# A change to a kernel

A Trainium2 kernel in Tile. Each change is traced through the code before it is run; then its result is given, and at the end why.

## The inputs

From the reference program:

~~~python
kernel_name = 'mk_flamingo_gated_d2_seqx_r4_61b352'
~~~

The reference program's inputs, by name, type and shape:

~~~text
x: float32 [4, 512, 512]
ctx_1024: float32 [4, 512, 256]
g_xattn: float32 [2]
g_ffn: float32 [2]
L0_xattn_Wq: float32 [128, 256]
L0_xattn_bq: float32 [128]
L0_xattn_Wk: float32 [128, 256]
L0_xattn_bk: float32 [128]
L0_ffn_pweight: float32 [512, 512, 4]
L0_ffn_nweight: float32 [512, 512, 4]
L0_ffn_exps: float32 [4]
L0_ffn_bexps: float32 [4]
L0_ffn_mask_weight: float32 [4]
L0_ffn_scale: float32 [1]
L0_ffn_pbias: float32 [512, 4]
L0_ffn_nbias: float32 [512, 4]
L0_ffn_biasscale: float32 [1]
L1_xattn_Wq: float32 [512, 2048]
L1_xattn_Wk: float32 [256, 2048]
L1_xattn_Wv: float32 [256, 2048]
L1_xattn_Wo: float32 [2048, 512]
L1_xattn_gq: float32 [128]
L1_xattn_gk: float32 [128]
L1_ffn_topk_idx: int32 [2, 256, 4]
L1_ffn_topk_weight: float32 [2, 256, 4]
L1_ffn_gate_weight: float32 [16, 352, 512]
L1_ffn_up_weight: float32 [16, 352, 512]
L1_ffn_down_weight: float32 [16, 512, 352]
~~~

## The kernel

This version passes the check below. Parts that the changes do not touch are left out, as marked.

~~~python
import heapq
from contextlib import ExitStack
import concourse.bass as bass
import concourse.tile as tile
from concourse import mybir
from concourse.masks import make_identity
from concourse._compat import with_exitstack
F32 = mybir.dt.float32
I32 = mybir.dt.int32
AF = mybir.ActivationFunctionType
ALU = mybir.AluOpType
AX = mybir.AxisListType
P = 128
NB = 4
S = 512
DM = 512
CD = 256
D = 128
H = 16
G = 2
NG = H // G
NE = 16
FF = 352
TOPK = 4
NBITS = 4
NC = S // P
KC = DM // P
CC = CD // P
FCH = [(0, 128), (128, 128), (256, 96)]
NSLOT = 2 * NE - 1
SPILL = 1
TB = 32
NT = P // TB
EPS = 1e-5
STEP = float(2**NBITS - 1)
MAGIC = 12582912.0
SMALL = {}
_at = 0
for _name, _n in (
    ("g_xattn", 2), ("g_ffn", 2), ("exps", NBITS), ("bexps", NBITS), ("mask", NBITS),
    ("scale", 1), ("biasscale", 1), ("bq", 1), ("bk", 1), ("gq", 1), ("gk", 1),
    ("pbias", KC * NBITS), ("nbias", KC * NBITS), ("topw", NC * TOPK),
):
    SMALL[_name] = (_at, _at + _n)
    _at += _n
NSMALL = _at
# ... lines 47 to 66 left out
):
    nc = tc.nc
    const = ctx.enter_context(tc.tile_pool(name="const", bufs=1))
    work = ctx.enter_context(tc.tile_pool(name="work", bufs=2))
    tiny = ctx.enter_context(tc.tile_pool(name="tiny", bufs=8))
    psum = ctx.enter_context(tc.tile_pool(name="psum", bufs=2, space=bass.MemoryType.PSUM))
    dram = ctx.enter_context(tc.tile_pool(name="dram", bufs=1, space=bass.MemoryType.DRAM))
    layer0 = ExitStack()
    pool0 = layer0.enter_context(tc.tile_pool(name="layer0", bufs=2))
    def ps(tag, bufs):
        return psum.tile([P, 512], F32, tag=tag, bufs=bufs, name=tag)
    def ps_a():
        return ps("psA", 3)
    def ps_s():
        return ps("psS", 2)
    def ps_t():
        return ps("psT", 2)
    def ps_o():
        return ps("psO", 1)
    def big():
        return work.tile([P, 4, 512], F32, tag="big", bufs=2, name="big")
    def lnt():
        return work.tile([P, KC, S], F32, tag="lnT", bufs=2, name="lnT")
    def row(tag, bufs):
        return work.tile([P, 512], F32, tag=tag, bufs=bufs, name=tag)
    def col(n, tag, bufs=8):
        return tiny.tile([P, n], F32, tag=tag, bufs=bufs, name=tag)
    x_sb = const.tile([P, NB * NC, DM], F32, name="x_sb")
# ... lines 95 to 98 left out
    def load_ctx(b):
        t = work.tile([P, CC, S], F32, tag="ctx", name="ctx")
        for c in range(CC):
            nc.sync.dma_start(t[:, c, :], ctxT_v[:, c, b * S : (b + 1) * S])
        ctxs[b] = t
    xTs = {}
    def load_x(b):
        nc.sync.dma_start(x_sb[:, b * NC : (b + 1) * NC, :], x_v[:, b * NC : (b + 1) * NC, :])
    wk_v = wk1_d.rearrange("(c p) n -> p c n", p=P)
    wv_v = wv1_d.rearrange("(c p) n -> p c n", p=P)
    GD = G * D
    groups = [(b, g) for b in range(NB) for g in range(NG)]
    wkv_of = {}
    def cols(m):
        g = groups[m][1]
        return slice(g * GD, (g + 1) * GD)
    def load_wkv(m):
        t = work.tile([P, CC, 2, GD], F32, tag="wkv", name="wkv")
        nc.sync.dma_start(t[:, :, 0, :], wk_v[:, :, cols(m)])
        nc.sync.dma_start(t[:, :, 1, :], wv_v[:, :, cols(m)])
        wkv_of[m] = t
    wqk0 = work.tile([P, G, DM], F32, tag="wo", name="wqk0")
# ... lines 121 to 124 left out
    small = const.tile([P, NSMALL], F32, name="small")
    nc.sync.dma_start(small, small_d)
    load_wkv(0)
    load_x(0)
    load_ctx(1)
    topi = const.tile([P, NC * TOPK], I32, name="topi")
    ident = const.tile([P, P], F32, name="ident")
    make_identity(nc, ident)
    ones = const.tile([P, P], F32, name="ones")
    nc.gpsimd.memset(ones, 1.0)
    mhalf = const.tile([P, 16], F32, name="mhalf")
    nc.gpsimd.memset(mhalf, -0.5)
    same = const.tile([P, P], F32, name="same")
    nc.vector.tensor_reduce(
# ... lines 139 to 143 left out
    mine = const.tile([P, G * S // TB], F32, name="mine")
# ... lines 145 to 149 left out
    def sm(name):
        lo, hi = SMALL[name]
        return small[:, lo:hi]
    tg = const.tile([P, 4], F32, name="tg")
    nc.scalar.activation(tg, small[:, 0:4], AF.Tanh)
    gqk = const.tile([P, 1], F32, name="gqk")
    nc.vector.tensor_scalar(gqk, sm("gq"), sm("gk"), -float(D) ** -0.5, ALU.mult, ALU.mult)
    def rsqrt(out, v, n):
        nc.gpsimd.tensor_tensor(out, v, mhalf[:, :n], ALU.pow)
    clock, pending, serial = [0], [], iter(range(1 << 30))
    def later(n, f):
        heapq.heappush(pending, (clock[0] + n, next(serial), f))
    def tick(n=1):
        clock[0] += n
        while pending and pending[0][0] <= clock[0]:
            heapq.heappop(pending)[2]()
    def rows_stats(b):
        stats = {}
        def chunk(c):
            if c == 0:
                stats["mv"] = tiny.tile([P, NC, 2], F32, tag="mv", name="mv")
            st = col(6, "st")
            nc.vector.bn_stats(st, x_sb[:, b * NC + c, :])
            nc.vector.bn_aggr(stats["mv"][:, c, :], st)
            if c == NC - 1:
                ve = col(NC, "ve")
                nc.vector.tensor_scalar(ve, stats["mv"][:, :, 1], EPS, None, ALU.add)
                stats["rs"] = col(NC, "rs")
                rsqrt(stats["rs"], ve, NC)
        return [lambda c=c: chunk(c) for c in range(NC)], stats
    def normalised(b, c, mv, rs):
        xn = row("y", 2)
        nc.vector.tensor_scalar(
            xn, x_sb[:, b * NC + c, :], mv[:, c, 0:1], rs[:, c : c + 1], ALU.subtract, ALU.mult
        )
        return xn
    def turned_rows(b, kept, make):
        pieces, stats = rows_stats(b)
        def chunk(c):
            if c == 0:
                kept[b] = make()
            xn = normalised(b, c, stats["mv"], stats["rs"])
            pt = ps_t()
            def turn():
                for k in range(KC):
                    nc.tensor.transpose(
                        pt[:, k * P : (k + 1) * P], xn[:, k * P : (k + 1) * P], ident
                    )
            later(3, turn)
            later(4, lambda: nc.scalar.copy(
                kept[b][:, :, c * P : (c + 1) * P], pt.rearrange("p (k q) -> p k q", k=KC)
            ))
        return pieces + [lambda c=c: chunk(c) for c in range(NC)]
    def turn_probs(e, tP, c):
        nc.vector.transpose(tP[:, :, c, :], e.rearrange("p (j r) -> p j r", r=TB))
    def move_probs(tP):
        pT = work.tile([P, NT, NC, P], F32, tag="big", bufs=2, name="big")
        for g in range(NT):
            for t in range(NT):
                nc.sync.dma_start(
                    pT[t * TB : (t + 1) * TB, g].rearrange("r j q -> r (j q)"),
                    tP[g * TB : (g + 1) * TB, t * NC : (t + 1) * NC].rearrange("r j c q -> r (j c q)"),
                )
        return pT
    def add_to_x(t, src, gate):
        nc.vector.scalar_tensor_tensor(x_sb[:, t, :], src, gate, x_sb[:, t, :], ALU.mult, ALU.add)
    qk0, es0, at0, gate0 = {}, {}, {}, {}
    def l0_heads(b, a):
        pp = ps_a()
        for c in range(CC):
            nc.tensor.matmul(
                pp, (wq0, wk0)[a][:, c, :], ctxs[b][:, c, :], start=(c == 0), stop=(c == CC - 1)
            )
            tick()
        qk0[b, a] = t = row("qT", 3)
        later(0, lambda: nc.scalar.activation(t, pp, AF.Identity, bias=sm(("bq", "bk")[a])))
# ... lines 226 to 230 left out
        def top():
            nmax = col(1, "nmax")
            nc.vector.tensor_reduce(nmax, sc, AX.X, ALU.max, negate=True)
            es0[b, c] = row("prob", 3)
            nc.scalar.activation(es0[b, c], sc, AF.Exp, bias=nmax, accum_out=den)
        def share():
            rden = col(1, "rden")
            nc.vector.reciprocal(rden, den)
            nc.vector.tensor_scalar(es0[b, c], es0[b, c], rden, None, ALU.mult)
        later(0, top)
        later(2, share)
    def l0_turn(b, c):
        if c == 0:
            at0[b] = big()
        e, pt = es0.pop((b, c)), ps_t()
        for k in range(KC):
            nc.tensor.transpose(pt[:, k * P : (k + 1) * P], e[:, k * P : (k + 1) * P], ident)
        dst = at0[b][:, :, c * P : (c + 1) * P]
        copy = nc.vector.tensor_copy if c % 2 else nc.scalar.copy
        later(0, lambda: copy(dst, pt.rearrange("p (k q) -> p k q", k=KC)))
        tick(0.5)
    def l0_stats(b):
        pieces, stats = rows_stats(b)
        def gates():
            gate0[b] = gr = col(NC, "gr", 3)
            nc.vector.tensor_scalar(gr, stats["rs"], tg[:, 0:1], None, ALU.mult)
            gm = col(NC, "gm", 3)
            nc.vector.scalar_tensor_tensor(gm, stats["mv"][:, :, 0], -1.0, gr, ALU.mult, ALU.mult)
            for c in range(NC):
                x_c = x_sb[:, b * NC + c, :]
                later(c, lambda x_c=x_c, c=c: nc.scalar.activation(
                    x_c, x_c, AF.Identity, bias=gm[:, c : c + 1]
                ))
        return pieces[:-1] + [lambda: (pieces[-1](), later(3, gates))]
    def l0_rows(b, c):
        if c == 0:
            xTs[b] = lnt()
        pt = ps_t()
        for k in range(KC):
            nc.tensor.transpose(
                pt[:, k * P : (k + 1) * P], x_sb[:, b * NC + c, k * P : (k + 1) * P], ident
            )
        later(0, lambda: nc.scalar.copy(
            xTs[b][:, :, c * P : (c + 1) * P], pt.rearrange("p (k q) -> p k q", k=KC)
        ))
        tick(0.5)
    def l0_apply(b, c, amid):
        pp = ps_a()
        for k in range(KC):
            if k == KC // 2:
                amid()
            nc.tensor.matmul(
                pp, xTs[b][:, k, c * P : (c + 1) * P], at0[b][:, k, :], start=(k == 0), stop=(k == KC - 1)
            )
            tick()
        later(1, lambda: add_to_x(b * NC + c, pp, gate0[b][:, c : c + 1]))
    em = const.tile([P, NBITS], F32, name="em")
# ... lines 288 to 290 left out
    nc.vector.tensor_scalar(em, em, sm("scale"), None, ALU.mult)
    w0 = work.tile([P, KC, DM], F32, tag="tP", bufs=2, name="w0")
    pw_v = pw_d.rearrange("(c p) n o -> c p n o", p=P)
    nw_v = nw_d.rearrange("(c p) n o -> c p n o", p=P)
    HB = NBITS // 2
    def load_bits(i):
        c, n = divmod(i, 2)
        pw = pool0.tile([P, HB, DM], F32, tag="pw", name="pw")
        nw = pool0.tile([P, HB, DM], F32, tag="nw", name="nw")
        nc.sync.dma_start(pw, pw_v[c, :, n * HB : (n + 1) * HB, :])
        nc.sync.dma_start(nw, nw_v[c, :, n * HB : (n + 1) * HB, :])
        return pw, nw
    def weigh_bits(i):
        c, n = divmod(i, 2)
        pw, nw = bits[i]
        def add(j):
            bit = n * HB + j
            e = em[:, bit : bit + 1]
            if bit == 0:
                nc.vector.tensor_scalar(w0[:, c, :], pw[:, j, :], e, None, ALU.mult)
            else:
                nc.vector.scalar_tensor_tensor(
                    w0[:, c, :], pw[:, j, :], e, w0[:, c, :], ALU.mult, ALU.add
                )
        def more():
            if i + 2 < 2 * KC:
                bits[i + 2] = load_bits(i + 2)
# ... lines 318 to 324 left out
    def layer0_attention():
# ... lines 326 to 331 left out
        stats = l0_stats(0)
        l0_heads(0, 0)
        l0_heads(0, 1)
        for c in range(NC):
            keys_values(0, [c])
            l0_score(0, c)
            if c > 1:
                l0_rows(0, 2 * c - 4)
                l0_rows(0, 2 * c - 3)
            later(4, stats[c])
            if c > 1:
                l0_turn(0, c - 2)
# ... lines 344 to 351 left out
        for b in range(NB):
            stats = l0_stats(b + 1) if b + 1 < NB else None
            for c in range(NC):
                if c % 2 and 2 * b + (c + 1) // 2 < 2 * KC:
                    weigh_bits(2 * b + (c + 1) // 2)
                if b == 0 and c < 2:
                    keys_values(1, [2 * c, 2 * c + 1])
                if b == 0 and c == 1:
                    load_ctx(2)
                l0_apply(b, c, lambda: l0_score(b + 1, c) if b + 1 < NB else None)
                if b == 1:
                    later(3, lambda: next(bias_on, None))
                if b == NB - 2:
                    later(4, rows0[0][c])
                if b == NB - 1:
                    for f in (rows0[1][c], rows0[0][NC + c]):
                        later(2, f)
                    for j in range(2):
                        later(1 + j, lambda: next(route_on, None))
                    continue
                l0_rows(b + 1, c)
                later(2, stats[c])
                if c > 0:
                    l0_turn(b + 1, c - 1)
            if b + 2 < NB:
                l0_heads(b + 2, 0)
            if b + 1 < NB:
                l0_turn(b + 1, NC - 1)
            if b + 2 < NB:
                l0_heads(b + 2, 1)
                load_ctx(b)
        later(8, load_wq(0))
        load_wo(0)
        load_wo(1)
        first_rows = turned_rows(0, lx1, lnt)
        for b in range(NB - 1):
            for c in range(NC):
                linear(b, turned0[b], [c])
                for j in range(3):
                    later(1 + j, lambda: next(route_on, None))
                later(3, rows0[b + 1][NC + c])
                if b < NB - 2:
                    later(2, rows0[b + 2][c])
                if b == NB - 3:
                    later(4, first_rows[c])
                if b == NB - 2 and c < NC // 2:
                    for j in range(2):
                        later(2 * j, first_rows[NC + 2 * c + j])
        combine_rows(0)
        queries(0, 0)
        queries(0, 1)
        later(8, load_wq(1))
        linear(NB - 1, turned0[NB - 1], [0, 1])
    def bcast(ap, shape):
        return ap.to_broadcast(shape)
    tw = const.tile([P, NC * TOPK], F32, name="tw")
    nc.vector.tensor_scalar(tw, sm("topw"), tg[:, 3:4], 0.5, ALU.mult, ALU.mult)
    posi = const.tile([P, TOPK, NC], I32, name="posi")
    toki = const.tile([P, NC], I32, name="toki")
    rowi = const.tile([P, NSLOT], I32, name="rowi")
    wrow = const.tile([P, KC + len(FCH), NE], I32, name="wrow")
    over = const.tile([P, 1], I32, name="over")
    list_d = dram.tile([NSLOT * P, 1], I32, name="list_d")
    xn_d = dram.tile([S, DM], F32, name="xn_d")
    y_d = dram.tile([NSLOT * P, DM], F32, name="y_d")
    more_d = dram.tile([NSLOT * P, DM], F32, name="more_d")
    def route():
        def small_tile(shape, tag, dtype=F32):
            return pool0.tile(shape, dtype, tag=tag, bufs=1, name=tag)
        CE = [P, NC, NE]
        lower = small_tile([P, P], "lower")
        nc.gpsimd.affine_select(
            lower, ones, [[1, P]], ALU.is_gt, 0.0, base=0, channel_multiplier=-1
        )
        yield
        ei = small_tile([P, NE], "ei", I32)
        nc.gpsimd.iota(ei, [[1, NE]], base=0, channel_multiplier=0)
        ef = small_tile([P, NE], "ef")
        nc.vector.tensor_copy(ef, ei)
        yield
        nc.gpsimd.iota(toki, [[P, NC]], base=0, channel_multiplier=1)
        parti = small_tile([P, 1], "parti", I32)
        nc.gpsimd.iota(parti, [[0, 1]], base=0, channel_multiplier=1)
        partf = small_tile([P, 1], "partf")
        nc.vector.tensor_copy(partf, parti)
        yield
        zero = row("xgT", 1)
        nc.gpsimd.memset(zero, 0.0)
        blank = y_d[(NE + SPILL) * P :, :].rearrange("(s p) d -> p s d", p=P)
        nc.gpsimd.dma_start(blank, zero.unsqueeze(1).broadcast_to([P, NSLOT - NE - SPILL, DM]))
        none = small_tile([P, NSLOT], "none", I32)
        nc.gpsimd.memset(none, 0)
        nc.gpsimd.dma_start(list_d.rearrange("(p b) o -> p (b o)", p=P), none)
        yield
        idx = small_tile([P, NC * TOPK], "idx")
        nc.vector.tensor_copy(idx, topi)
        idx_v = idx.rearrange("p (c k) -> p c k", k=TOPK)
        ef_b = ef.unsqueeze(1).broadcast_to(CE)
        hit = work.tile([P, NT, G, NC, TB], F32, tag="tK", bufs=1, name="hit").rearrange(
# ... lines 451 to 518 left out
        KE = [P, NE, NE]
# ... lines 520 to 534 left out
    def list_rows():
        for k in range(TOPK):
            for c in range(NC):
                nc.gpsimd.indirect_dma_start(
                    out=list_d[:, :],
                    out_offset=bass.IndirectOffsetOnAxis(ap=posi[:, k, c : c + 1], axis=0),
                    in_=toki[:, c : c + 1],
                    in_offset=None,
                )
                yield
        nc.gpsimd.dma_start(rowi, list_d.rearrange("(b p) o -> p (b o)", p=P))
    brow, turned0 = [], {}
    def bias_row():
        db = const.tile([P, KC, NBITS], F32, name="db")
        dbf = db.rearrange("p c n -> p (c n)")
        nc.vector.tensor_tensor(dbf, sm("pbias"), sm("nbias"), ALU.subtract)
        bcol = const.tile([P, KC], F32, name="bcol")
        lo = SMALL["bexps"][0]
        nc.vector.tensor_scalar(bcol, db[:, :, 0], small[:, lo : lo + 1], None, ALU.mult)
        for n in range(1, NBITS):
            nc.vector.scalar_tensor_tensor(
                bcol, db[:, :, n], small[:, lo + n : lo + n + 1], bcol, ALU.mult, ALU.add
            )
        yield
        nc.vector.tensor_scalar(bcol, bcol, -1.0, 1.0, ALU.max, ALU.min)
        nc.vector.tensor_scalar(bcol, bcol, STEP, None, ALU.mult)
        nc.vector.tensor_scalar(bcol, bcol, MAGIC, None, ALU.add)
        nc.vector.tensor_scalar(bcol, bcol, MAGIC, None, ALU.subtract)
        nc.vector.tensor_scalar(bcol, bcol, 1.0 / STEP, sm("biasscale"), ALU.mult, ALU.mult)
        nc.vector.tensor_scalar(bcol, bcol, tg[:, 2:3], None, ALU.mult)
        yield
        pb = ps_o()
        for c in range(KC):
            bb = tiny.tile([P, P], F32, tag="bb", bufs=2, name="bb")
            nc.vector.tensor_scalar(bb, ones, bcol[:, c : c + 1], None, ALU.mult)
            nc.tensor.matmul(pb[:, c * P : (c + 1) * P], bb, ident, start=True, stop=True)
        yield
        brow.append(row("xg", 1))
        nc.vector.tensor_copy(brow[0], pb)
    def linear(b, lx, chunks):
        for c in chunks:
            t = b * NC + c
            nc.gpsimd.tensor_tensor(x_sb[:, t, :], x_sb[:, t, :], brow[0], ALU.add)
            pp = ps_a()
            for k in range(KC):
                nc.tensor.matmul(
                    pp, lx[:, k, c * P : (c + 1) * P], w0[:, k, :], start=(k == 0), stop=(k == KC - 1)
                )
                tick()
            later(1, lambda t=t, pp=pp: add_to_x(t, pp, tg[:, 2:3]))
    lx1 = {}
    wq_v = wq1_d.rearrange("(c p) n -> p c n", p=P)
    wo_v = wo1_d.rearrange("(h p) n -> p h n", p=P)
    wq_of, wo_of = {}, {}
    q_of, lxs_of, halves, rq_of, kn_of, k_of, v_of, o_of = {}, {}, {}, {}, {}, {}, {}, {}
    turned, moved, ends = {}, {}, {}
    n_heads = G * len(groups)
    HS, HK = S // 2, KC // 2
    def load_wq(m):
        w = work.tile([P, KC, GD], F32, tag="wq", bufs=1, name="wq")
        nc.sync.dma_start(w, wq_v[:, :, cols(m)])
        sums = work.tile([P, 3, HK, D], F32, tag="wqs", bufs=1, name="wqs")
        def quarter(h, a):
            return w[:, a * HK : (a + 1) * HK, h * D : (h + 1) * D]
        def combine():
            s1, s2, s4 = (sums[:, j] for j in range(3))
            s3 = quarter(1, 0)
            nc.gpsimd.tensor_tensor(s1, quarter(1, 0), quarter(1, 1), ALU.add)
            nc.gpsimd.tensor_tensor(s2, s1, quarter(0, 0), ALU.subtract)
            nc.gpsimd.tensor_tensor(s3, quarter(0, 0), s3, ALU.subtract)
            nc.gpsimd.tensor_tensor(s4, quarter(0, 1), s2, ALU.subtract)
            wq_of[m] = [quarter(0, 0), quarter(0, 1), s4, quarter(1, 1), s1, s2, s3]
        return combine
    def combine_rows(b):
        t = lx1[b]
        sums = work.tile([P, 3, HK, HS], F32, tag="lxs", bufs=1, name="lxs")
        def quarter(a, c):
            return t[:, a * HK : (a + 1) * HK, c * HS : (c + 1) * HS]
        t2, t3, t4 = (sums[:, j] for j in range(3))
        t1 = quarter(0, 1)
        nc.vector.tensor_tensor(t3, quarter(1, 1), quarter(0, 1), ALU.subtract)
        nc.vector.tensor_tensor(t1, quarter(0, 1), quarter(0, 0), ALU.subtract)
        nc.vector.tensor_tensor(t2, quarter(1, 1), t1, ALU.subtract)
        nc.vector.tensor_tensor(t4, quarter(1, 0), t2, ALU.subtract)
        lxs_of[b] = [quarter(0, 0), quarter(1, 0), quarter(1, 1), t4, t1, t2, t3]
    def load_wo(m):
        g = groups[m][1]
        t = work.tile([P, G, DM], F32, tag="wo", name="wo")
        nc.sync.dma_start(t, wo_v[:, g * G : (g + 1) * G, :])
        wo_of[m] = t
    def keys_values(m, chunks):
        b, wkv = groups[m][0], wkv_of[m]
        if m not in v_of:
            kn_of[m] = work.tile([P, NC, GD], F32, tag="kn", bufs=1, name="kn")
            v_of[m] = work.tile([P, NC, GD], F32, tag="v", bufs=3, name="v")
        kn, v = kn_of[m], v_of[m]
        def copies(c, pp):
            nc.scalar.copy(kn[:, c, :], pp[:, 0:GD])
            nc.scalar.copy(v[:, c, :], pp[:, GD : 2 * GD])
        for c in chunks:
            pp = ps_a()
            for k in range(CC):
                nc.tensor.matmul(
                    pp,
                    ctxs[b][:, k, c * P : (c + 1) * P],
                    wkv[:, k, :, :].rearrange("p a n -> p (a n)"),
                    start=(k == 0),
                    stop=(k == CC - 1),
                )
                tick()
            later(1, lambda c=c, pp=pp: copies(c, pp))
        if chunks[-1] < NC - 1:
            return
        st = {}
        def squares():
            st["kss"] = col(NC * G, "kss")
            sq = work.tile([P, NC, GD], F32, tag="sq", bufs=1, name="ksq")
            def chunk(c):
                for h in range(G):
                    at = slice(h * D, (h + 1) * D)
                    nc.scalar.activation(
                        sq[:, c, at], kn[:, c, at], AF.Square,
                        accum_out=st["kss"][:, c * G + h : c * G + h + 1],
                    )
            for c in range(NC):
                later(c, lambda c=c: chunk(c))
        def scale():
            kss = st["kss"]
            nc.vector.tensor_scalar(kss, kss, 1.0 / D, EPS, ALU.mult, ALU.add)
            rk = col(NC * G, "rk")
            rsqrt(rk, kss, NC * G)
            kn_v = kn.rearrange("p c (h d) -> p c h d", h=G)
            nc.gpsimd.tensor_tensor(
                kn_v, kn_v,
                rk.rearrange("p (c h) -> p c h", h=G).unsqueeze(3).broadcast_to([P, NC, G, D]),
                ALU.mult,
            )
        def turn():
            st["tK"] = work.tile([P, NT, G, NC, TB], F32, tag="tK", bufs=1, name="tK")
            for c in range(NC):
                nc.vector.transpose(
                    st["tK"][:, :, :, c, :].rearrange("p j h q -> p h j q"),
                    kn[:, c, :].rearrange("p (h j r) -> p h j r", h=G, r=TB),
                )
        def put_out():
            st["k_d"] = dram.tile([NT, TB, NT, G * P], F32, tag="k_d", bufs=2, name="k_d")
            nc.scalar.dma_start(
                st["k_d"].rearrange("t r j q -> (t r) (j q)"),
                st["tK"].rearrange("p j h c q -> p (j h c q)"),
            )
        def take_in():
            kT = work.tile([P, NT, G, P], F32, tag="kT", name="kT")
            for j in range(NT):
                nc.scalar.dma_start(
                    kT[j * TB : (j + 1) * TB].rearrange("r t h q -> r t (h q)"),
                    st["k_d"][:, :, j, :].rearrange("t r q -> r t q"),
                )
            k_of[m] = kT
        later(2, squares)
        later(6, scale)
        later(11, turn)
        later(14, put_out)
        later(18, take_in)
    def queries(m, part):
        ws, xs = wq_of[m], lxs_of[groups[m][0]]
        def product(j, out, start):
            for k in range(HK):
                nc.tensor.matmul(
                    out, ws[j][:, k, :], xs[j][:, k, :], start=start and k == 0, stop=k == HK - 1,
                    skip_group_check=True,
                )
                tick(0.5)
        if part == 0:
            px, py = ps_a(), ps_a()
            q_of[m] = q0, q1 = [row("qT", 3) for h in range(G)]
            u = row("u", 1)
            u2, u3 = u[:, 0:HS], u[:, HS:S]
            halves[m] = (px, py, u2, u3)
            def second():
                nc.scalar.copy(u2, px[:, 0:HS])
                nc.vector.tensor_tensor(u2, px[:, HS:S], u2, ALU.add)
            def fourth():
                nc.vector.tensor_tensor(u3, py[:, 0:HS], u2, ALU.add)
                nc.vector.tensor_tensor(q1[:, HS:S], py[:, HS:S], u3, ALU.add)
            product(0, px[:, 0:HS], True)
            product(5, px[:, HS:S], False)
            later(0, second)
            product(6, py[:, 0:HS], True)
            product(4, py[:, HS:S], False)
            later(0, fourth)
            return
        px, py, u2, u3 = halves.pop(m)
        q0, q1 = q_of[m]
        sq = work.tile([P, G, S], F32, tag="sq", bufs=1, name="sq")
        def upper():
            nc.scalar.copy(q0[:, 0:HS], px[:, 0:HS])
            nc.vector.tensor_tensor(q1[:, 0:HS], px[:, HS:S], u3, ALU.add)
        def lower():
            nc.vector.tensor_tensor(q0[:, HS:S], py[:, HS:S], u2, ALU.add)
            for h in (1, 0):
                nc.scalar.activation(sq[:, h, :], q_of[m][h], AF.Square)
            for h in (0, 1):
                nc.scalar.activation(q_of[m][h], q_of[m][h], AF.Identity, scale=gqk)
        product(1, px[:, 0:HS], False)
        product(3, px[:, HS:S], True)
        later(0, upper)
        product(2, py[:, HS:S], False)
        later(0, lower)
        n = G * S // TB
        st = {}
        def part():
            st["part"] = col(n, "part", 2)
            nc.vector.tensor_reduce(
                st["part"], sq.rearrange("p h (j r) -> p (h j) r", r=TB), AX.X, ALU.add,
                apply_transpose=True,
            )
        def total():
            st["pq"] = ps_t()
            nc.tensor.matmul(st["pq"][:, 0:n], same, st["part"], start=True, stop=True)
        def scale():
            own = col(n, "own", 2)
            nc.vector.tensor_tensor(own, st["pq"][:, 0:n], mine, ALU.mult)
            v = col(G * NC, "qss")
            nc.vector.tensor_reduce(v, own.rearrange("p (c a) -> p c a", a=NT), AX.X, ALU.add)
            nc.vector.tensor_scalar(v, v, 1.0 / D, EPS, ALU.mult, ALU.add)
            rq_of[m] = col(G * NC, "rq")
            rsqrt(rq_of[m], v, G * NC)
        later(2, part)
        later(8, total)
        later(9, scale)
    def scores(i, c):
        m, h = divmod(i, G)
        sc = ps_s()
        nc.tensor.matmul(
            sc, q_of[m][h][:, c * P : (c + 1) * P], k_of[m][:, :, h, :], start=True, stop=True
        )
        st = {}
        def top():
            scale = rq_of[m][:, h * NC + c : h * NC + c + 1]
            st["e"] = row("prob", 3)
            st["den"] = col(1, "den")
            e, x, top = st["e"], sc, col(1, "top")
            if i == n_heads - 1:
                e = e.rearrange("p (k t r) -> p k t r", k=NC, r=TB)
                x = sc.rearrange("p (t k r) -> p k t r", t=NT, r=TB)
            nc.vector.tensor_scalar(e, x, scale, 3.0e38, ALU.mult, ALU.min, accum_out=top)
            nc.scalar.activation(
                st["e"], st["e"], AF.Exp, bias=top, scale=-1.0, accum_out=st["den"]
            )
        def share():
            rden = col(1, "rden")
            nc.vector.reciprocal(rden, st["den"])
            nc.gpsimd.tensor_tensor(st["e"], st["e"], rden.broadcast_to([P, S]), ALU.mult)
        def turn():
            if i == n_heads - 1:
                ends[c] = st["e"]
                return
            if c == 0:
                turned[i] = work.tile([P, S // TB, NC, TB], F32, tag="tP", bufs=2, name="tP")
            turn_probs(st["e"], turned[i], c)
            if c == NC - 1:
                moved[i] = move_probs(turned.pop(i))
        tick()
        later(0, top)
        later(2, share)
        later(4, turn)
    def values(i):
        m, h = divmod(i, G)
        if h == 0:
            o_of[m] = work.tile([P, G, S], F32, tag="oT", name="oT")
        v, oT, pT = v_of[m], o_of[m], moved.pop(i)
        po = ps_o()
        for k in range(NC):
            nc.tensor.matmul(
                po, v[:, k, h * D : (h + 1) * D], pT[:, :, k, :], start=(k == 0), stop=(k == NC - 1)
            )
            tick()
        def copy():
            nc.scalar.copy(
                oT[:, h, :].rearrange("p (c g r) -> p c g r", c=NC, r=TB),
                po.rearrange("p (g c r) -> p c g r", c=NC, r=TB),
            )
        later(0, copy)
    def end_turn(c):
        if c == 0:
            ends["pT"] = big()
        e, pt = ends.pop(c), ps_t()
        for k in range(NC):
            nc.tensor.transpose(pt[:, k * P : (k + 1) * P], e[:, k * P : (k + 1) * P], ident)
        tick(0.5)
        dst = ends["pT"][:, :, c * P : (c + 1) * P]
        copy = nc.scalar.copy if c % 2 else nc.vector.tensor_copy
        later(0, lambda: copy(dst, pt.rearrange("p (k q) -> p k q", k=NC)))
    def end_values(c):
        m, h = divmod(n_heads - 1, G)
        po = ps_a()
        for k in range(NC):
            nc.tensor.matmul(
                po[:, 0:P], v_of[m][:, k, h * D : (h + 1) * D],
                ends["pT"][:, k, c * P : (c + 1) * P], start=(k == 0), stop=(k == NC - 1),
            )
        tick(1)
        later(0, lambda: nc.scalar.copy(o_of[m][:, h, c * P : (c + 1) * P], po[:, 0:P]))
    def project(m, chunks):
        b, g = groups[m]
        oT, wo = o_of[m], wo_of[m]
        def add(t, pp):
            add_to_x(t, pp, tg[:, 1:2])
            if g == NG - 1 and b > 0:
                nc.sync.dma_start(out_v[:, t, :], x_sb[:, t, :])
        for c in chunks:
            pp = (ps_a, ps_o, ps_t, ps_a)[c]()
            for j in range(G):
                nc.tensor.matmul(
                    pp, oT[:, j, c * P : (c + 1) * P], wo[:, j, :], start=(j == 0), stop=(j == G - 1)
                )
                tick()
            later(1, lambda t=b * NC + c, pp=pp: add(t, pp))
# ... lines 853 to 855 left out
    def moe_rows():
        pieces, stats = rows_stats(0)
        def chunk(c):
            xn = normalised(0, c, stats["mv"], stats["rs"])
            later(1, lambda: nc.sync.dma_start(xn_d[c * P : (c + 1) * P, :], xn))
        return pieces + [lambda c=c: chunk(c) for c in range(NC)]
    def gather(out, table, k, s):
        nc.gpsimd.indirect_dma_start(
            out=out,
            out_offset=None,
            in_=table,
            in_offset=bass.IndirectOffsetOnAxis(
                ap=wrow[: out.shape[0], k, s - NE : s - NE + 1], axis=0
            ),
        )
    def load_hidden(s):
        gu = moe.tile([P, 2, KC, FF], F32, tag="gu", name="gu")
        if s < NE:
            nc.sync.dma_start(gu[:, 0], gate_d[s].rearrange("(c p) n -> p c n", p=P))
            nc.sync.dma_start(gu[:, 1], up_d[s].rearrange("(c p) n -> p c n", p=P))
        else:
            for k in range(KC):
                gather(gu[:, 0, k, :], gate_v, k, s)
                gather(gu[:, 1, k, :], up_v, k, s)
        blocks.setdefault(s, {})["gu"] = gu
    def load_down(s):
        dn = moe.tile([P, len(FCH), DM], F32, tag="dn", name="dn")
        if s < NE:
            nc.sync.dma_start(dn[:, 0:2, :], down_d[s, 0:256, :].rearrange("(c p) n -> p c n", p=P))
            nc.sync.dma_start(dn[:96, 2, :], down_d[s, 256:352, :])
        else:
            for f, (_, n) in enumerate(FCH):
                gather(dn[:n, f, :], down_v, KC + f, s)
        blocks.setdefault(s, {})["dn"] = dn
    def load_rows(s):
        xg = row("xg", 1)
        nc.gpsimd.indirect_dma_start(
            out=xg,
            out_offset=None,
            in_=xn_d[:, :],
            in_offset=bass.IndirectOffsetOnAxis(ap=rowi[:, s : s + 1], axis=0),
        )
        blocks.setdefault(s, {})["xg"] = xg
    def rows_T(st):
        pt = ps_t()
        for k in range(KC):
            nc.tensor.transpose(pt[:, k * P : (k + 1) * P], st["xg"][:, k * P : (k + 1) * P], ident)
        st["xgT"] = row("xgT", 1)
        nc.scalar.copy(st["xgT"], pt)
    def hidden(st, a):
        st[a] = ps_a()
        for k in range(KC):
            nc.tensor.matmul(
                st[a][:, :FF], st["xgT"][:, k * P : (k + 1) * P], st["gu"][:, a, k, :],
                start=(k == 0), stop=(k == KC - 1),
            )
            tick(0.7)
    def gate(st):
        hh = moe.tile([P, FF], F32, tag="hh", name="hh")
        nc.scalar.activation(hh, st[0][:, :FF], AF.Tanh, scale=0.5)
        nc.vector.scalar_tensor_tensor(hh, hh, 1.0, st[0][:, :FF], ALU.add, ALU.mult)
        st["hh"] = hh
    def gated(st):
        nc.vector.tensor_tensor(st["hh"], st["hh"], st[1][:, :FF], ALU.mult)
    def hidden_T(st):
        pt = ps_t()
        for f, (lo, n) in enumerate(FCH):
            nc.tensor.transpose(pt[:n, f * P : (f + 1) * P], st["hh"][:, lo : lo + n], ident)
        hT = moe.tile([P, len(FCH) * P], F32, tag="hT", name="hT")
        nc.scalar.copy(hT[:, 0 : 2 * P], pt[:, 0 : 2 * P])
        nc.scalar.copy(hT[:96, 2 * P :], pt[:96, 2 * P : 3 * P])
        st["hT"] = hT
    def down(st):
        st["py"] = ps_a()
        for f, (_, n) in enumerate(FCH):
            nc.tensor.matmul(
                st["py"], st["hT"][:n, f * P : (f + 1) * P], st["dn"][:n, f, :],
                start=(f == 0), stop=(f == len(FCH) - 1),
            )
            tick()
    def keep_rows(s, st, table):
        y = row("y", 2)
        nc.vector.tensor_copy(y, st["py"])
        nc.sync.dma_start(table[s * P : (s + 1) * P, :], y)
# ... lines 940 to 955 left out
    def spill():
        with tc.If(n_over[0] > SPILL):
            zero = row("xgT", 1)
            nc.vector.memset(zero, 0.0)
            nc.sync.dma_start(
                more_d.rearrange("(s p) d -> p s d", p=P),
                zero.unsqueeze(1).broadcast_to([P, NSLOT, DM]),
            )
            further(NE + SPILL)
            for c in range(NC):
                for k in range(TOPK):
                    add_to_x(c, rows_of(more_d, c, k), tw[:, c * TOPK + k : c * TOPK + k + 1])
                nc.sync.dma_start(out_v[:, c, :], x_sb[:, c, :])
    def rows_of(table, c, k):
        yg = row("y", 2)
        nc.gpsimd.indirect_dma_start(
            out=yg,
            out_offset=None,
            in_=table[:, :],
            in_offset=bass.IndirectOffsetOnAxis(ap=posi[:, k, c : c + 1], axis=0),
        )
        return yg
    def add_row(c, k):
        yg = rows_of(y_d, c, k)
        def add():
            add_to_x(c, yg, tw[:, c * TOPK + k : c * TOPK + k + 1])
            if k == TOPK - 1:
                nc.sync.dma_start(out_v[:, c, :], x_sb[:, c, :])
        later(6, add)
    n_over, blocks = [], {}
    def count_over():
        n_over.append(nc.values_load(over[0:1, 0:1], min_val=0, max_val=NE - 1))
    def block_work(s, then):
        st = lambda: blocks[s]
        work_of = {
            (0, 0): [lambda: rows_T(st())],
            (0, 1): [lambda: hidden(st(), 0), lambda: later(1, lambda: gate(st()))],
            (0, 2): [lambda: hidden(st(), 1), lambda: later(1, lambda: gated(st()))],
            (1, 0): [lambda: hidden_T(st())],
            (1, 2): [lambda: down(st()), lambda: later(1, lambda: keep_rows(s, st(), y_d))],
        }
        if then is not None:
            work_of[0, 3] = [lambda: load_hidden(then)]
            work_of[1, 1] = [lambda: load_rows(then)]
            work_of[1, 3] = [lambda: load_down(then)]
        return work_of
    extra = {}
    def put(i, quarter, *fs):
        extra.setdefault((i, quarter), []).extend(fs)
    first = (NG + 3) * G
    last = first + 2 * (NE + SPILL)
    order = list(range(NE, NE + SPILL)) + list(range(NE))
    put(2, 3, lambda: load_hidden(order[0]))
    put(4, 3, lambda: load_down(order[0]))
    list_on = list_rows()
    for j in range(NC * TOPK + 1):
        put(2 + j // 2, j % 2 * 2, lambda: next(list_on, None))
    for j, f in enumerate(moe_rows()):
        put(first - 3 + j // 4, j % 4, f)
    put(first - 1, 0, lambda: load_rows(order[0]))
    for j, s in enumerate(order):
        for (i, quarter), fs in block_work(s, order[j + 1] if s != order[-1] else None).items():
            put(first + 2 * j + i, quarter, *fs)
    put(last, 3, count_over)
    for c in range(NC):
        for k in range(TOPK):
            put(last + 1 + c, k, lambda c=c, k=k: add_row(c, k))
    for b in range(1, NB):
        i = (b - 1) * NG * G + NG
        for j, f in enumerate(turned_rows(b, lx1, lnt)):
            put(i + j // NC * (1 + j % NC), 3 if j >= NC else j, f)
        put(b * NG * G - 2, 1, lambda b=b: combine_rows(b))
        if b > 1:
            put(i, 3, lambda b=b: load_ctx(b))
    n, M = G * len(groups), len(groups)
    manual = ctx.enter_context(ExitStack())
    manual.enter_context(tc.manual_schedule())
    layer0_attention()
    layer0.close()
    moe = ctx.enter_context(tc.tile_pool(name="moe", bufs=1))
    for c in (2, 3):
        put(0, c - 1, lambda c=c: linear(NB - 1, turned0[NB - 1], [c]))
    def step(i):
        m, h = divmod(i, G)
        pieces = [[], [], [], []]
        if i >= G:
            pieces[0 if h else 2].append(lambda: values(i - G))
        if i == n - 1:
            pieces[1].append(lambda: project(m - 1, [0, 1]))
            pieces[2] += [lambda: project(m - 1, [2, 3]), lambda: end_turn(0)]
            pieces[3] += [lambda: values(i - 1), lambda: end_turn(1)]
            pieces[3] += [lambda: end_values(0), lambda: end_turn(2), lambda: end_values(1)]
            pieces[3] += [lambda: project(m, [0]), lambda: end_turn(3), lambda: end_values(2)]
            pieces[3] += [lambda: project(m, [1]), lambda: end_values(3)]
            pieces[3] += [lambda: project(m, [2]), lambda: project(m, [3])]
        if h == 0:
            if 0 < m < M - 1:
                pieces[0].append(lambda: keys_values(m + 1, [0, 1]))
                pieces[1].append(lambda: keys_values(m + 1, [2, 3]))
            if m + 2 < M:
                pieces[2].append(lambda: load_wkv(m + 2))
            if m + 1 < M:
                pieces[3].append(lambda: queries(m + 1, 0))
        elif i < n - 1:
            if m + 1 < M:
                pieces[1].append(lambda: queries(m + 1, 1))
            if m + 2 < M:
                pieces[2].append(lambda: later(6, load_wq(m + 2)))
            if m > 0:
                pieces[2].append(lambda: project(m - 1, [0, 1]))
                pieces[3].append(lambda: project(m - 1, [2, 3]))
                if m + 1 < M:
                    pieces[3].append(lambda: later(2, lambda: load_wo(m + 1)))
            else:
                pieces[3].append(lambda: tick(8))
        for quarter in range(4):
            if i < n:
                scores(i, quarter)
            more = extra.get((i, quarter), [])
            for f in more + pieces[quarter] if h and quarter == 2 else pieces[quarter] + more:
                f()
    for i in range(n):
        step(i)
    tick(20)
    manual.close()
    spill()
def _arrange(inputs):
    import numpy as np
    a = {k: np.asarray(v) for k, v in inputs.items()}
    def all_partitions(v):
        return np.broadcast_to(v.reshape(1, -1), (P, v.size))
    def on_partitions(v, chunks):
        return v.reshape(chunks, P, -1).transpose(1, 0, 2).reshape(P, -1)
    rep = {
        "g_xattn": a["g_xattn"], "g_ffn": a["g_ffn"], "exps": a["L0_ffn_exps"],
        "bexps": a["L0_ffn_bexps"], "mask": a["L0_ffn_mask_weight"], "scale": a["L0_ffn_scale"],
        "biasscale": a["L0_ffn_biasscale"],
    }
# ... lines 1094 to 1099 left out
    parts["nbias"] = on_partitions(a["L0_ffn_nbias"], KC)
    parts["topw"] = on_partitions(a["L1_ffn_topk_weight"].reshape(NC * P, TOPK), NC)
    arrays = {
        "x": a["x"].reshape(NB * S, DM),
        "ctxT": a["ctx_1024"].reshape(NB * S, CD).T,
        "small": np.concatenate([parts[k] for k in SMALL], axis=1),
        "topi": on_partitions(a["L1_ffn_topk_idx"].reshape(NC * P, TOPK), NC),
        "wq0": a["L0_xattn_Wq"].T,
        "wk0": a["L0_xattn_Wk"].T,
# ... lines 1109 to 1119 left out
def kernel(**inputs):
# ... lines 1121 to 1124 left out
    for name, a in _arrange(inputs).items():
        arrays[f"in_{name}_dram"] = a
        args.append(
            nc.dram_tensor(
# ... lines 1129 to 1131 left out
    args.append(nc.dram_tensor("out_0_dram", (NB * S, DM), F32, kind="ExternalOutput").ap())
# ... lines 1133 to 1137 left out
~~~

## The check

Each version is built for the chip and then run in the instruction-level simulator with its race detector on. The run must end, and the outputs must be finite and agree with the reference within bounds. A version can fail by a data race, a semaphore race, a deadlock, NaN or inf, wrong values, a read of memory that it has not written, or a refusal by the build. The simulator fills memory that was never written with NaN and refuses most reads of bytes that still belong to an earlier tile. Tile gives a tile its slot at its first write; tiles of one tag take their slots in the order in which the code first writes them, while other ready work may be reordered; a deadlock over slots is found when the kernel is built. The race detector takes semaphore waits and drains, with what follows from them, as order. Queue order serves between TensorE's matmuls and transposes, except in the row-tile case below; on another engine it does not order a compute instruction's write after an earlier compute instruction's read, whatever the distance. It also counts as data races, when nothing orders them, two engines on one PSUM bank and 32-partition quadrant, reads included; two matmuls from different row tiles of one tiling mode into one bank and quadrant; and two Pool instructions in which different Q7 cores both read or both write the same 16 partitions, the cores being counted from each operand's start partition. A wait on an engine's compute instruction covers its earlier compute instructions. Most reads of SBUF or PSUM bytes last written under another tensor's name are refused, padding included.

## Change 1, to the kernel above

~~~diff
--- before.py
+++ after.py
@@ -28,6 +28,7 @@
 CC = CD // P
 FCH = [(0, 128), (128, 128), (256, 96)]
 NSLOT = 2 * NE - 1
+SWITCH = (12, 28)
 SPILL = 1
 TB = 32
 NT = P // TB
@@ -167,14 +168,14 @@
         stats = {}
         def chunk(c):
             if c == 0:
-                stats["mv"] = tiny.tile([P, NC, 2], F32, tag="mv", name="mv")
-            st = col(6, "st")
+                stats["mv"] = tiny.tile([P, NC, 2], F32, tag="mv", bufs=3, name="mv")
+            st = col(6, "st", 3)
             nc.vector.bn_stats(st, x_sb[:, b * NC + c, :])
             nc.vector.bn_aggr(stats["mv"][:, c, :], st)
             if c == NC - 1:
-                ve = col(NC, "ve")
+                ve = col(NC, "ve", 3)
                 nc.vector.tensor_scalar(ve, stats["mv"][:, :, 1], EPS, None, ALU.add)
-                stats["rs"] = col(NC, "rs")
+                stats["rs"] = col(NC, "rs", 3)
                 rsqrt(stats["rs"], ve, NC)
         return [lambda c=c: chunk(c) for c in range(NC)], stats
     def normalised(b, c, mv, rs):
@@ -380,7 +381,7 @@
             if b + 2 < NB:
                 l0_heads(b + 2, 1)
                 load_ctx(b)
-        later(8, load_wq(0))
+        load_wq(0)()
         load_wo(0)
         load_wo(1)
         first_rows = turned_rows(0, lx1, lnt)
@@ -397,10 +398,9 @@
                 if b == NB - 2 and c < NC // 2:
                     for j in range(2):
                         later(2 * j, first_rows[NC + 2 * c + j])
-        combine_rows(0)
-        queries(0, 0)
-        queries(0, 1)
-        later(8, load_wq(1))
+        for h in range(G):
+            queries(0, h)
+        load_wq(1)()
         linear(NB - 1, turned0[NB - 1], [0, 1])
     def bcast(ap, shape):
         return ap.to_broadcast(shape)
@@ -586,13 +586,18 @@
     wq_v = wq1_d.rearrange("(c p) n -> p c n", p=P)
     wo_v = wo1_d.rearrange("(h p) n -> p h n", p=P)
     wq_of, wo_of = {}, {}
-    q_of, lxs_of, halves, rq_of, kn_of, k_of, v_of, o_of = {}, {}, {}, {}, {}, {}, {}, {}
+    q_of, sq_of, lxs_of, halves, rq_of, kn_of, k_of, v_of, o_of = {}, {}, {}, {}, {}, {}, {}, {}, {}
     turned, moved, ends = {}, {}, {}
     n_heads = G * len(groups)
     HS, HK = S // 2, KC // 2
+    def by_quarters(m):
+        return SWITCH[0] <= m < SWITCH[1]
     def load_wq(m):
         w = work.tile([P, KC, GD], F32, tag="wq", bufs=1, name="wq")
         nc.sync.dma_start(w, wq_v[:, :, cols(m)])
+        if not by_quarters(m):
+            wq_of[m] = w
+            return lambda: None
         sums = work.tile([P, 3, HK, D], F32, tag="wqs", bufs=1, name="wqs")
         def quarter(h, a):
             return w[:, a * HK : (a + 1) * HK, h * D : (h + 1) * D]
@@ -607,11 +612,10 @@
         return combine
     def combine_rows(b):
         t = lx1[b]
-        sums = work.tile([P, 3, HK, HS], F32, tag="lxs", bufs=1, name="lxs")
+        sums = work.tile([P, 4, HK, HS], F32, tag="lxs", bufs=1, name="lxs")
         def quarter(a, c):
             return t[:, a * HK : (a + 1) * HK, c * HS : (c + 1) * HS]
-        t2, t3, t4 = (sums[:, j] for j in range(3))
-        t1 = quarter(0, 1)
+        t1, t2, t3, t4 = (sums[:, j] for j in range(4))
         nc.vector.tensor_tensor(t3, quarter(1, 1), quarter(0, 1), ALU.subtract)
         nc.vector.tensor_tensor(t1, quarter(0, 1), quarter(0, 0), ALU.subtract)
         nc.vector.tensor_tensor(t2, quarter(1, 1), t1, ALU.subtract)
@@ -647,7 +651,7 @@
             return
         st = {}
         def squares():
-            st["kss"] = col(NC * G, "kss")
+            st["kss"] = col(NC * G, "kss", 3)
             sq = work.tile([P, NC, GD], F32, tag="sq", bufs=1, name="ksq")
             def chunk(c):
                 for h in range(G):
@@ -661,7 +665,7 @@
         def scale():
             kss = st["kss"]
             nc.vector.tensor_scalar(kss, kss, 1.0 / D, EPS, ALU.mult, ALU.add)
-            rk = col(NC * G, "rk")
+            rk = col(NC * G, "rk", 3)
             rsqrt(rk, kss, NC * G)
             kn_v = kn.rearrange("p c (h d) -> p c h d", h=G)
             nc.gpsimd.tensor_tensor(
@@ -695,7 +699,28 @@
         later(11, turn)
         later(14, put_out)
         later(18, take_in)
-    def queries(m, part):
+    def queries(m, h):
+        b, wq = groups[m][0], wq_of[m]
+        if h == 0:
+            sq_of[m] = work.tile([P, G, S], F32, tag="sq", bufs=1, name="sq")
+            q_of[m] = []
+        sq = sq_of[m]
+        pp = ps_a()
+        for k in range(KC):
+            nc.tensor.matmul(
+                pp, wq[:, k, h * D : (h + 1) * D], lx1[b][:, k, :], start=(k == 0), stop=(k == KC - 1)
+            )
+            tick()
+        def copies():
+            nc.scalar.activation(sq[:, h, :], pp, AF.Square)
+            qT = row("qT", 3)
+            nc.scalar.activation(qT, pp, AF.Identity, scale=gqk)
+            q_of[m].append(qT)
+        later(1, copies)
+        if h < G - 1:
+            return
+        square_sums(m, sq)
+    def quarter_queries(m, part):
         ws, xs = wq_of[m], lxs_of[groups[m][0]]
         def product(j, out, start):
             for k in range(HK):
@@ -740,6 +765,8 @@
         later(0, upper)
         product(2, py[:, HS:S], False)
         later(0, lower)
+        square_sums(m, sq)
+    def square_sums(m, sq):
         n = G * S // TB
         st = {}
         def part():
@@ -754,10 +781,10 @@
         def scale():
             own = col(n, "own", 2)
             nc.vector.tensor_tensor(own, st["pq"][:, 0:n], mine, ALU.mult)
-            v = col(G * NC, "qss")
+            v = col(G * NC, "qss", 3)
             nc.vector.tensor_reduce(v, own.rearrange("p (c a) -> p c a", a=NT), AX.X, ALU.add)
             nc.vector.tensor_scalar(v, v, 1.0 / D, EPS, ALU.mult, ALU.add)
-            rq_of[m] = col(G * NC, "rq")
+            rq_of[m] = col(G * NC, "rq", 3)
             rsqrt(rq_of[m], v, G * NC)
         later(2, part)
         later(8, total)
@@ -784,7 +811,7 @@
         def share():
             rden = col(1, "rden")
             nc.vector.reciprocal(rden, st["den"])
-            nc.gpsimd.tensor_tensor(st["e"], st["e"], rden.broadcast_to([P, S]), ALU.mult)
+            nc.vector.tensor_scalar(st["e"], st["e"], rden, None, ALU.mult)
         def turn():
             if i == n_heads - 1:
                 ends[c] = st["e"]
@@ -797,7 +824,7 @@
         tick()
         later(0, top)
         later(2, share)
-        later(4, turn)
+        later(3, turn)
     def values(i):
         m, h = divmod(i, G)
         if h == 0:
@@ -981,7 +1008,7 @@
             add_to_x(c, yg, tw[:, c * TOPK + k : c * TOPK + k + 1])
             if k == TOPK - 1:
                 nc.sync.dma_start(out_v[:, c, :], x_sb[:, c, :])
-        later(6, add)
+        later(10, add)
     n_over, blocks = [], {}
     def count_over():
         n_over.append(nc.values_load(over[0:1, 0:1], min_val=0, max_val=NE - 1))
@@ -1019,12 +1046,13 @@
     put(last, 3, count_over)
     for c in range(NC):
         for k in range(TOPK):
-            put(last + 1 + c, k, lambda c=c, k=k: add_row(c, k))
+            put(last + 1 + (c * TOPK + k) // 3, (c * TOPK + k) % 3, lambda c=c, k=k: add_row(c, k))
     for b in range(1, NB):
         i = (b - 1) * NG * G + NG
         for j, f in enumerate(turned_rows(b, lx1, lnt)):
             put(i + j // NC * (1 + j % NC), 3 if j >= NC else j, f)
-        put(b * NG * G - 2, 1, lambda b=b: combine_rows(b))
+        if (b + 1) * NG > SWITCH[0]:
+            put(2 * max(b * NG, SWITCH[0]) - 2, 1, lambda b=b: combine_rows(b))
         if b > 1:
             put(i, 3, lambda b=b: load_ctx(b))
     n, M = G * len(groups), len(groups)
@@ -1037,9 +1065,11 @@
         put(0, c - 1, lambda c=c: linear(NB - 1, turned0[NB - 1], [c]))
     def step(i):
         m, h = divmod(i, G)
+        q = m + 1
+        late, late_before = by_quarters(q), by_quarters(m)
         pieces = [[], [], [], []]
         if i >= G:
-            pieces[0 if h else 2].append(lambda: values(i - G))
+            pieces[0 if i == n - 1 or h and late else 2].append(lambda: values(i - G))
         if i == n - 1:
             pieces[1].append(lambda: project(m - 1, [0, 1]))
             pieces[2] += [lambda: project(m - 1, [2, 3]), lambda: end_turn(0)]
@@ -1050,29 +1080,35 @@
             pieces[3] += [lambda: project(m, [2]), lambda: project(m, [3])]
         if h == 0:
             if 0 < m < M - 1:
-                pieces[0].append(lambda: keys_values(m + 1, [0, 1]))
-                pieces[1].append(lambda: keys_values(m + 1, [2, 3]))
+                pieces[0].append(lambda: keys_values(q, [0, 1]))
+                pieces[1].append(lambda: keys_values(q, [2, 3]))
             if m + 2 < M:
-                pieces[2].append(lambda: load_wkv(m + 2))
-            if m + 1 < M:
-                pieces[3].append(lambda: queries(m + 1, 0))
+                pieces[2 if late else 3].append(lambda: load_wkv(m + 2))
+            if m >= 2 and not late_before:
+                pieces[3].append(lambda: project(m - 2, [2, 3]))
+                pieces[3].append(lambda: later(4, lambda: load_wo(m)))
+            if late and q < M:
+                pieces[3].append(lambda: quarter_queries(q, 0))
         elif i < n - 1:
-            if m + 1 < M:
-                pieces[1].append(lambda: queries(m + 1, 1))
+            if q < M and not late:
+                pieces[0].append(lambda: queries(q, 0))
+            if q < M:
+                pieces[1].append(lambda: (quarter_queries if late else queries)(q, 1))
             if m + 2 < M:
                 pieces[2].append(lambda: later(6, load_wq(m + 2)))
-            if m > 0:
+            if late:
                 pieces[2].append(lambda: project(m - 1, [0, 1]))
-                pieces[3].append(lambda: project(m - 1, [2, 3]))
-                if m + 1 < M:
-                    pieces[3].append(lambda: later(2, lambda: load_wo(m + 1)))
-            else:
+            if m >= 1:
+                pieces[3].append(lambda: project(m - 1, [2, 3] if late else [0, 1]))
+            if late and q < M:
+                pieces[3].append(lambda: later(2, lambda: load_wo(q)))
+            if m == 0:
                 pieces[3].append(lambda: tick(8))
         for quarter in range(4):
             if i < n:
                 scores(i, quarter)
             more = extra.get((i, quarter), [])
-            for f in more + pieces[quarter] if h and quarter == 2 else pieces[quarter] + more:
+            for f in more + pieces[quarter] if late and h and quarter == 2 else pieces[quarter] + more:
                 f()
     for i in range(n):
         step(i)
~~~

### Trace

1. Hunks in order.
 - `SWITCH = (12, 28)` is added.
 - `rows_stats` cuts mv, st, ve and rs from 8 to 3 slots. kss, rk, qss and rq are cut the same way.
 - Layer 0 calls `load_wq(0)()` and drops `combine_rows(0)`.
 - `load_wq` skips `wqs` outside 12..27.
 - `combine_rows` puts t1 in a fourth `lxs` piece.
 - A new direct `queries` joins the renamed `quarter_queries`, and `square_sums` is split off.
 - `share` moves to Vector, `turn` from 4 to 3, `add` from 6 to 10.
 - `add_row` goes to three per step. `step` moves values, project, load_wo, load_wkv and queries.

2. Does `mv` at 3 slots close a cycle? A slot is held from `bn_aggr` to the last `normalised` or `gates`. In the `linear` loop at b=1, `rows0[2]` is normalised, `rows0[3]` is measured (`later(2, ...)`) and `first_rows[c]` is measured (`later(4, ...)`), which is three. `rows0[1]` must be finished. Its last piece was queued at b=0, c=3 with delay 3, and `linear(1, .., [0])` ticks 4 before the new ones are queued. Three fit exactly. At layer 0's b=3 the set is stats(3), rows0[0] and rows0[1], at most three. `rs` follows the same lives more briefly. How `rows0` is built lies in the omitted lines.

3. Direct queries for m=0. `lx1[0]` is complete: the last two pieces are queued at b=2, c=1, the later copy falls at +6, and c=2 and c=3 tick 8. `load_wq(1)()` overwrites the single wq slot after all eight matmuls are issued. `square_sums` is pushed at clock T: part T+2, total T+8, scale T+9. `copies` for h=1 is at T+1, so `sq` is whole before `part`. `linear` gives T+8, the tick in `scores(0, 0)` gives T+9, and `top` runs one tick later with `rq_of[0]` present.

4. qT, 3 slots. `queries(q, 0)` runs at odd quarter 0, when q_of[m][0] is already dead. The two new rows take the third slot and that one. `quarter_queries` writes q1 first, then q0, again with only q_of[m][1] still needed.

5. Switch into quarters, m=11. `load_wq(12)` is called at step 21 quarter 2, after `queries(11, 1)` in quarter 1. `combine` fires six ticks on, in step 22 quarter 0. `combine_rows(1)` sits at 2*max(8,12)-2 = 22, quarter 1, and `quarter_queries(12, 0)` is in quarter 3. Both lists exist by then. b=2 and b=3 combine at 30 and 46. The last users of the single `lxs` slot are at steps 29 and 45.

6. Switch out, m=27. `load_wq(28)` at step 53 quarter 2 follows `quarter_queries(27, 1)` in quarter 1 and stores plain `w`. Does `queries(28, ..)` read a spoilt `lx1[3]`? The old in-place `t1 = quarter(0, 1)` would have spoilt it, but t1 is now `sums[:, 0]`, so the rows are intact. The order `[..., t4, t1, t2, t3]` and the formulas are unchanged.

7. Is each projection done once? For group g, chunks [0,1] come at m=g+1, h=1. Chunks [2,3] come there if by_quarters(g+2), else at m=g+2, h=0 under `not late_before`, the same predicate. g=10 goes entirely in step 23; g=26 splits over steps 55 and 56; g=29 over 61 and 62; g=30 and g=31 in step 63. wo: load_wo(11) at step 22 after project(9), (12) at step 23 after project(10), (28) at step 56 after project(26). Two slots suffice. oT: o_of[m+2] is first written at step 2m+6, after project(m,[2,3]) at 2m+4.

8. Do the routed rows see finished x? project(7,[2,3]) is at step 18 quarter 3. Its last add fires on the tick of `scores(19, 0)`, before the first `moe_rows` piece in step 19 quarter 0.

9. PSUM slots. psA early: each queries tile closes on the next scores tick. At step 22 quarter 3, project's c=3 tile, px and py make at most three, and the first one-tick product closes c=3. psO early: `values` in quarter 2 is copied on the quarter 3 scores tick, before project c=1. psT early: total falls in odd quarter 3, turned rows in the next quarter 0, and project c=2 in even quarter 3, so at most two are open.

10. sq, one slot. The key squares end about T+5 after even quarter 1; the query squares start in odd quarter 1 and `part` reads in quarter 2. They do not interleave. k_of needs 18 ticks: 5+5+5+5 reach 20 by odd quarter 1. At m=1, without project in quarter 3, 21 is reached in odd quarter 2. v, three slots: v_of[m+3] is written at step 2m+4, after the read at 2m+3.

11. prob, 3 slots. top falls due at T and turn at T+3, with at least one tick per quarter. The fourth top is due no earlier than T+3 and has a later serial, so turn comes first. `big`: moved[i-2] is read in step i quarter 0 or 2, before moved[i] is written.

12. "y" with `later(10, add)` and two slots. Each quarter of steps 57 to 61 ticks 5. Row 0 is called at T, row 1 at T+5. Quarter 2 reaches T+10 on the last matmul tick of `values`, firing add 0. Only then does `pieces[quarter] + more` call row 2. That ordering holds because `late` is false there. Row 15 is at step 62 quarter 0 after one tick; row 14 was called 6 earlier and row 13 had fallen due. Two are open. Are fractional clocks a risk? The 0.7 ticks end at step 54, and adding whole numbers afterwards gives the same double.

13. `share` on Vector takes a [P, 1] fp32 scalar in SBUF, which is legal. The Trainium skill (VectorE: DVE Perf Modes) warns that the pipeline drain does not protect a statistic used as the next instruction's scalar. Here `reciprocal` writes `rden` through a tile, so a semaphore is generated for the dependency.

14. Space. lxs grows by 2048 B; eight tiny tags lose five 32 B slots each, 1280 B. Net +768 B.
 - const: 35808.
 - work: big, lnT and tP 49152; ctx, wkv, wo, kT and oT 40960; y, qT and prob 16384; wq 4096; wqs 3072; lxs 8192; kn 4096; v 12288; sq 4096; tK 4096; u, xg and xgT 6144. Sum 152576.
 - tiny: 3520.
 - moe: 20352.
 - Total 212256.
 The Trainium skill (SBUF) gives about 208 KiB usable, about 212800, so about 600 B remain. With pw and nw at 16384, layer 0 leaves about 4500 B for route's small tiles, several of which are in omitted lines. The printed sum fits; the rest cannot be formed.

15. Weighing. No ordering or slot fault was found. The tightest new access is the third `add_row` gather into "y", closed by the `values` tick firing `add` before `more` runs. The residual risk is space in unseen tiles or a tiny slot count. The forecast is a pass.

Verdict before the run: it passes the check (chance of passing: 83 in 100).

### Result

The version passed the check. It also gave the right result on a Trainium2 chip.

## Why change 1 passed

A near version deadlocked:

~~~text
DeadlockException: Deadlock detected!
Tile prob_1613 (needed by I-1616, InstTensorScalarPtr from kernel.py::780) is waiting for a slot of tag 'prob' (without tag= or offset=, a tile's tag is its name) of pool 'work' (bufs=3); all of that tag's slots are held by prob_1551, prob_1558, prob_1606.
Tile psS_1682 (needed by I-1683, InstMatmult from kernel.py::768) is waiting for a slot of tag 'psS' (without tag= or offset=, a tile's tag is its name) of pool 'psum' (bufs=2); all of that tag's slots are held by psS_1604, psS_1659.
If the tiles on a line above must be live at the same time, raise bufs= for their tag or give some of them another tag.
[cut]
~~~

From that version to this one (the hunks that bear on the fault; 17 others are left out):

~~~diff
--- before.py
+++ after.py
@@ -798,5 +825,5 @@
         later(0, top)
         later(2, share)
-        later(8, turn)
+        later(3, turn)
     def values(i):
         m, h = divmod(i, G)
~~~

The easiest place to break is the three-slot tag "prob". In `scores`, each `top` first writes a new tile on Vector, and before the last head a slot frees only when `turn` has read it. The line that holds is `later(3, turn)`. Each `scores` call ticks at least once, so the tick of the third following call reaches T+3 and traces the oldest `turn` before that call's `top` is even queued.

The near version has `later(8, turn)`. The near version's `step` is not printed. If its step 1 calls the quarter form of `queries` only in quarter 1, the count is: scores at T, T+1, then `queries` adds three ticks, scores at T+5 and T+6. The fourth `top` is due at T+6 and the first `turn` at T+8, so the heap pops `top` first. In the manually ordered Vector stream the fourth prob write then stands before the transpose that would free its slot.

The message fits: `prob_1613`, needed by I-1616, an InstTensorScalarPtr, waits while `prob_1551`, `prob_1558` and `prob_1606` hold all three slots. `psS_1682` waits too, likely because the stalled `top` has not read its scores. The message names no step; step 1 is the likely one. The deciding rule comes from the code's tick order and the message's slot rule.

The trace in hindsight. The forecast was right. Step 11 decided it: `turn` is traced before the fourth `top`, since T+3 is reached within three `scores` calls and its serial is earlier. The recount agrees on step 14 (152576, 3520, 20352, total 212256, about 600 bytes left), on combines at steps 22, 30 and 46, and on the ten-tick "y" count of step 12. Steps 2 and 14 rested partly on left-out lines (`rows0`, small tiles of `route`); the pass settles the doubts about space and the three-slot tiny tags. Step 11 did not treat the last head, where `ends[c]` holds prob tiles longer: `end_turn(0)` in quarter 2 comes before the fourth `top`, queued in quarter 3.

To carry over. When a delay before a tile's last reader changes in a manually ordered tick schedule, count the fewest ticks across as many calls as the tag has slots, and check that the reader is traced before the next first write.
